# Attention stage: deeper score lookahead, later placement of the row-maximum transpose and the second-bank copy-out, and row DMAs moved to the GpSimd queue

A Trainium2 kernel in raw Bass, reviewed for correctness before it was run.

## The reference

~~~python
import numpy as np
import jax
import jax.numpy as jnp
def _softmax(x, axis=-1):
    return jax.nn.softmax(x, axis=axis)
def _gelu(x):
    return jax.nn.gelu(x, approximate=True)
def _silu(x):
    return jax.nn.silu(x)
def _sigmoid(x):
    return jax.nn.sigmoid(x)
def _layernorm(x, axis=-1, eps=1e-05):
    m = jnp.mean(x, axis=axis, keepdims=True)
    v = jnp.var(x, axis=axis, keepdims=True)
    return (x - m) / jnp.sqrt(v + eps)
def _scatter_add(tgt, idx, src, axis=0):
    return tgt.at[idx].add(src)
def _segment_sum(src, seg, n):
    return jax.ops.segment_sum(src, seg, n)
kernel_name = 'mk_sandwich_d1_jaxref_r4_72d827'
def setup_inputs(seed: int=0):
    np.random.seed(seed)
    _w = jnp.asarray
    def _L0_attn_setup():
        import jax, jax.numpy as jnp
        import numpy as np
        D_MODEL = 256
        NUM_HEADS = 16
        D_H = D_MODEL // NUM_HEADS
        BATCH, SEQ = (4, 512)
        key = jax.random.key(seed)
        kx, kq, kk, kv, ko = jax.random.split(key, 5)
        sigma = (2.0 / (D_MODEL + D_MODEL)) ** 0.5
        def trunc(k):
            return jax.random.truncated_normal(k, -3.0, 3.0, (D_MODEL, D_MODEL), dtype=jnp.float32) * sigma
        return {'x': jax.random.normal(kx, (BATCH, SEQ, D_MODEL), dtype=jnp.float32), 'Wq': trunc(kq), 'Wk': trunc(kk), 'Wv': trunc(kv), 'Wo': trunc(ko)}
    _L0_attn_in = _L0_attn_setup()
    def _L0_ffn_setup():
        import jax, jax.numpy as jnp
        import numpy as np
        ALPHA = 1.702
        LIMIT = 7.0
        TOP_K = 2
        key = jax.random.key(seed)
        ks = jax.random.split(key, 4)
        B, S, H, E, I = (2, 256, 256, 8, 512)
        return {'hidden_states': jax.random.normal(ks[0], (B, S, H), jnp.float32), 'router_weight': jax.random.normal(ks[1], (E, H), jnp.float32), 'router_bias': jnp.zeros((E,), jnp.float32), 'gate_up_proj': jax.random.normal(ks[2], (E, H, 2 * I), jnp.float32) * 0.02, 'gate_up_bias': jnp.zeros((E, 2 * I), jnp.float32), 'down_proj': jax.random.normal(ks[3], (E, I, H), jnp.float32) * 0.02, 'down_bias': jnp.zeros((E, H), jnp.float32)}
    _L0_ffn_in = _L0_ffn_setup()
    _d = {'L0_attn_x': _L0_attn_in['x'], 'L0_attn_Wq': _L0_attn_in['Wq'], 'L0_attn_Wk': _L0_attn_in['Wk'], 'L0_attn_Wv': _L0_attn_in['Wv'], 'L0_attn_Wo': _L0_attn_in['Wo'], 'L0_ffn_router_weight': _L0_ffn_in['router_weight'], 'L0_ffn_router_bias': _L0_ffn_in['router_bias'], 'L0_ffn_gate_up_proj': _L0_ffn_in['gate_up_proj'], 'L0_ffn_gate_up_bias': _L0_ffn_in['gate_up_bias'], 'L0_ffn_down_proj': _L0_ffn_in['down_proj'], 'L0_ffn_down_bias': _L0_ffn_in['down_bias']}
    _x0 = _d['L0_attn_x']
    _d['L0_attn_x'] = jax.random.normal(jax.random.fold_in(jax.random.key(seed), 1), (8, 1024, 256), dtype=_x0.dtype)
    del _x0
    return _d
def reference(L0_attn_x, L0_attn_Wq, L0_attn_Wk, L0_attn_Wv, L0_attn_Wo, L0_ffn_router_weight, L0_ffn_router_bias, L0_ffn_gate_up_proj, L0_ffn_gate_up_bias, L0_ffn_down_proj, L0_ffn_down_bias):
    def _L0_attn_ref(x, Wq, Wk, Wv, Wo):
        import jax, jax.numpy as jnp
        import numpy as np
        D_MODEL = 256
        NUM_HEADS = 16
        D_H = D_MODEL // NUM_HEADS
        BATCH, SEQ = (4, 512)
        B, S, D = x.shape
        H, Dh = (NUM_HEADS, D_H)
        q = jnp.einsum('oi,bsi->bso', Wq, x)
        k = jnp.einsum('oi,bsi->bso', Wk, x)
        v = jnp.einsum('oi,bsi->bso', Wv, x)
        q = q.reshape(B, S, H, Dh).transpose(0, 2, 1, 3)
        k = k.reshape(B, S, H, Dh).transpose(0, 2, 1, 3)
        v = v.reshape(B, S, H, Dh).transpose(0, 2, 1, 3)
        scale = 1.0 / jnp.sqrt(jnp.asarray(Dh, dtype=x.dtype))
        score = jnp.einsum('bhnd,bhmd->bhnm', q, k) * scale
        causal = jnp.tril(jnp.ones((S, S), dtype=bool))
        score = jnp.where(causal, score, -jnp.inf)
        attn = jax.nn.softmax(score, axis=-1)
        out = jnp.einsum('bhnm,bhmd->bhnd', attn, v)
        out = out.transpose(0, 2, 1, 3).reshape(B, S, D)
        return jnp.einsum('oi,bsi->bso', Wo, out)
    def _L0_ffn_ref(hidden_states, router_weight, router_bias, gate_up_proj, gate_up_bias, down_proj, down_bias):
        import jax, jax.numpy as jnp
        import numpy as np
        ALPHA = 1.702
        LIMIT = 7.0
        TOP_K = 2
        B, S, H = hidden_states.shape
        E, _, two_I = gate_up_proj.shape
        I = two_I // 2
        flat = hidden_states.reshape(B * S, H)
        logits = flat @ router_weight.T + router_bias
        scores = jax.nn.softmax(logits, axis=-1)
        topk_w, topk_idx = jax.lax.top_k(scores, TOP_K)
        gu = jnp.einsum('th,ehn->ten', flat, gate_up_proj) + gate_up_bias
        gate = jnp.minimum(gu[..., :I], LIMIT)
        up = jnp.clip(gu[..., I:], -LIMIT, LIMIT)
        glu = gate * jax.nn.sigmoid(gate * ALPHA)
        act = (up + 1.0) * glu
        down = jnp.einsum('tei,eih->teh', act, down_proj) + down_bias
        gathered = jnp.take_along_axis(down, topk_idx[:, :, None], axis=1)
        out = (gathered * topk_w[:, :, None]).sum(axis=1)
        return out.reshape(B, S, H)
    x = L0_attn_x
    x = x + _layernorm(_L0_attn_ref(_layernorm(x, axis=-1), L0_attn_Wq, L0_attn_Wk, L0_attn_Wv, L0_attn_Wo), axis=-1)
    x = x + _layernorm(_L0_ffn_ref(_layernorm(x, axis=-1), L0_ffn_router_weight, L0_ffn_router_bias, L0_ffn_gate_up_proj, L0_ffn_gate_up_bias, L0_ffn_down_proj, L0_ffn_down_bias), axis=-1)
    return x
_drawn_inputs = setup_inputs
def setup_inputs(seed=0):
    import zlib
    import numpy as np
    out = dict(_drawn_inputs(seed))
    spreads = {'L0_ffn_router_bias': (0.0, 0.486),
     'L0_ffn_gate_up_bias': (0.0, 0.1),
     'L0_ffn_down_bias': (0.0, 0.1)}
    factors = {}
    for name, (base, spread) in spreads.items():
        noise = np.random.default_rng([zlib.crc32(name.encode()), seed]).standard_normal(out[name].shape)
        drawn = base * np.exp(spread * noise) if base else spread * noise
        out[name] = jnp.asarray(drawn.astype(out[name].dtype))
    for name, factor in factors.items():
        out[name] = (out[name] * factor).astype(out[name].dtype)
    return out
~~~

## The kernel before

This version passed the check below.

Parts that the change does not touch are left out, as marked.

~~~python
from contextlib import ExitStack
import concourse.bass as bass
from concourse import mybir
ALU = mybir.AluOpType
ACT = mybir.ActivationFunctionType
AX = mybir.AxisListType
F32 = mybir.dt.float32
BF16 = mybir.dt.bfloat16
I32 = mybir.dt.int32
U32 = mybir.dt.uint32
P = 128
QUAD = 32
B, S, D = 8, 1024, 256
T = B * S
H, DH = 16, 16
KT = D // P
HALF = 512
NB = HALF // P
SB = S // P
PARTS = 3
E, I = 8, 512
TOPK = 2
EPS = 1e-5
SCALE = DH ** -0.5
ALPHA, LIMIT = 1.702, 7.0
MASKED = -1.0e30
ROWS = 6 * DH
ROWS_M = ROWS + 2
REGION = T + P
TILES = T * TOPK // P + E
DUMMY = E * REGION
SPARE = 12
ENTRIES = TILES + 4
def first_stage(nc, x, wq_t, wk_t, wv_t, qk_parts, v_aug, ident):
    STORES = 4 * PARTS + 1
    with ExitStack() as ctx:
        def sb(name, shape, dt=F32):
            return ctx.enter_context(nc.sbuf_tensor(name, shape, dt))
        def sem(name):
            return ctx.enter_context(nc.semaphore(name))
# ... lines 41 to 48 left out
        rstd = sb("a_rstd", [P, NB])
        xn_t = sb("xn_t", [P, 2, KT, HALF])
        rest = sb("rest", [P, 2, HALF])
        parts = sb("parts", [P, 2, PARTS, 4, HALF], BF16)
        vout = sb("vout", [P, 2, H, NB, 2 * DH])
        ps_t = ctx.enter_context(nc.psum_tensor("ps_t", [P, KT, HALF], F32))
        ps_m = ctx.enter_context(nc.psum_tensor("ps_m", [P, 4, HALF], F32))
        ps_v = ctx.enter_context(nc.psum_tensor("ps_v", [P, NB, D], F32))
# ... lines 57 to 65 left out
        qk_t = qk_parts.rearrange("(b m h) w z d (u t) -> b u z w m h d t", b=B, m=2, u=2)
        block = ctx.enter_context(nc.Block())
        @block.sync
        def _(sp):
            for j, w in enumerate((wq_t, wk_t)):
# ... lines 71 to 79 left out
            for u in range(2):
                sp.dma_start(xin[:, u], x_t[0, u]).then_inc(x_in[u], 16)
            with sp.Fori(0, B - 1) as b:
                for u in range(2):
                    sp.wait_ge(xn_ready, b * 2 + u + 1)
# ... lines 85 to 88 left out
            for u in range(2):
                sp.wait_ge(out_done[u], (B + 1) * STORES * 16)
        @block.vector
        def _(dve):
            dve.memset(vout[:], 1.0).then_inc(ones, 1)
            dve.sem_inc(rest1, 4)
            with dve.Fori(0, B) as b:
                for u in range(2):
                    n = b * 2 + u
# ... lines 98 to 113 left out
                    for m in range(4):
# ... lines 115 to 117 left out
                        dve.tensor_tensor(rest[:, m % 2], ps_m[:, m], parts[:, u, 0, m], ALU.subtract).then_inc(rest1, 1)
        @block.scalar
        def _(act):
            act.wait_ge(ones, 1)
            for u in range(2):
                act.sem_inc(out_done[u], STORES * 16)
            act.sem_inc(v_ready, 1)
            with act.Fori(0, B) as b:
                for u in range(2):
                    n = b * 2 + u
# ... lines 128 to 140 left out
                    act.activation(vout[:, u, :, :, 0:DH], ps_v[:].rearrange("p c (h d) -> p h c d", d=DH),
                                   ACT.Copy).then_inc(v_ready, 1)
        @block.gpsimd
        def _(pool):
            pool.sem_inc(part3, 2)
            with pool.Fori(0, B) as b:
                for u in range(2):
                    for m in range(4):
                        k = (b * 2 + u) * 4 + m
                        pool.wait_ge(part2, k + 1)
                        pool.tensor_tensor(parts[:, u, 2, m], rest[:, m % 2], parts[:, u, 1, m],
                                           ALU.subtract).then_inc(part3, 1)
        @block.tensor
        def _(pe):
            pe.wait_ge(weights_in, 48)
            with pe.Fori(0, B) as b:
                for u in range(2):
                    n = b * 2 + u
                    pe.wait_ge(xn_ready, n + 1)
                    for k in range(KT):
                        for c in range(NB):
                            last = pe.transpose(ps_t[:, k, c * P:(c + 1) * P], xn[:, u, c, k * P:(k + 1) * P], ident)
                    last.then_inc(xt_ps, 1)
                    pe.wait_ge(xt_ready, n + 1)
                    for m in range(4):
                        pe.wait_ge(rest1, n * 4 + m + 1)
                        for k in range(KT):
                            last = pe.matmul(ps_m[:, m], w_qk[:, k, m * P:(m + 1) * P], xn_t[:, u, k],
                                             start=(k == 0), stop=(k == KT - 1))
                        last.then_inc(qk_ps, 1)
                    pe.wait_ge(v_ready, n + 1)
                    for c in range(NB):
                        for k in range(KT):
                            last = pe.matmul(ps_v[:, c], xn_t[:, u, k, c * P:(c + 1) * P], w_v[:, k],
                                             start=(k == 0), stop=(k == KT - 1))
                    last.then_inc(v_ps, 1)
def attention_stage(nc, qk_parts, v_aug, o_t, ident_b, mask_qk, mask_kq):
    HEADS, QUADS = B * H, B * H // 4
    SETS, AHEAD = 3, 5
    MAXC = [(i, k0, min(HALF, (i + 1) * P - k0)) for i in range(SB) for k0 in range(0, (i + 1) * P, HALF)]
    EXPC = [(j, q0 := max(j * P, bank * HALF), (bank + 1) * HALF - q0)
            for bank in range(2) for j in range(SB) if j * P < (bank + 1) * HALF]
    NM, NE = len(MAXC), len(EXPC)
    RS, RE, RP = 3, 3, 12
    LOOP = QUADS // SETS
    with ExitStack() as ctx:
        def sb(name, shape, dt=F32):
            return ctx.enter_context(nc.sbuf_tensor(name, shape, dt))
        def sem(name):
            return ctx.enter_context(nc.semaphore(name))
        qs = sb("qs", [P, SETS * 4, S], BF16)
        ks = sb("ks", [P, SETS * 4, S], BF16)
        vs = sb("vs", [P, SETS * 4, SB, 2 * DH])
        cmax = sb("cmax", [P, 2, NM])
        rmax = sb("rmax", [P, 2, SB])
        mpart = sb("mpart", [P, 2, SB], BF16)
        mrow = sb("mrow", [2 * SB, P], BF16)
        pw = sb("pw", [P, RP, HALF])
        ot = sb("ot", [P, S])
        ps_s = ctx.enter_context(nc.psum_tensor("ps_s", [P, RS, HALF], F32))
        ps_e = ctx.enter_context(nc.psum_tensor("ps_e", [P, RE, HALF], F32))
        ps_o = ctx.enter_context(nc.psum_tensor("ps_o", [P, S], F32))
        loads = [sem(f"loads{s}") for s in range(SETS * 4)]
        rows_in = [sem(f"rows_in{s}") for s in range(SETS * 4)]
        ones = sem("b_ones")
        s_scores, s_cmax = sem("s_scores"), sem("s_cmax")
        s_rmax, s_mhi, s_mlo = sem("s_rmax"), sem("s_mhi"), sem("s_mlo")
        rows_ps, rows_sb = sem("rows_ps"), sem("rows_sb")
        e_scores, e_done = sem("e_scores"), sem("e_done")
        pv_done = sem("pv_done")
        o_copied = [sem(f"o_copied{k}") for k in range(2)]
        o_out = sem("o_out")
        rows_tile = ps_s[0:2 * SB, RS - 1, 0:P // 2].bitcast(BF16)
        first_bank = sum(q0 < HALF for j, q0, w in EXPC)
        first_out = 6
        def head(i, u, d):
            far = u * 4 + d
            return far % (SETS * 4), i + far // (SETS * 4)
        block = ctx.enter_context(nc.Block())
        @block.sync
        def _(sp):
            def load(n, slot):
                at = 0
                for z, often in ((0, 3), (1, 2), (2, 1)):
                    rows = slice(at, at + often * DH)
                    sp.dma_start(qs[rows, slot], qk_parts[n, 0, z:z + 1].broadcast_to([often, DH, S])).then_inc(loads[slot], 16)
                    sp.dma_start(ks[rows, slot], qk_parts[n, 1, 0:often]).then_inc(loads[slot], 16)
                    at += often * DH
                sp.dma_start(vs[:, slot], v_aug[n]).then_inc(loads[slot], 16)
            def rows(n, slot):
                sp.wait_ge(rows_sb, n + 1)
                sp.dma_start(qs[ROWS:ROWS_M, slot], mrow[:]).then_inc(rows_in[slot], 16)
            def turn(i, u, refill=True, more=True):
                quad = i * SETS + u
                if more:
                    for d in range(4, 8):
                        rows(quad * 4 + d, head(i, u, d)[0])
                for k in range(2):
                    sp.wait_ge(o_copied[k], quad + 2)
                sp.dma_start(o_t[quad], ot[:]).then_inc(o_out, 16)
                if refill:
                    for d in range(4):
                        load((quad + SETS) * 4 + d, u * 4 + d)
            for n in range(SETS * 4):
                load(n, n)
            for n in range(4):
                rows(n, n)
            with sp.Fori(0, LOOP - 1) as i:
                for u in range(SETS):
                    turn(i, u)
            for quad in range((LOOP - 1) * SETS, QUADS):
                turn(quad // SETS, quad % SETS, refill=quad + SETS < QUADS, more=quad + 1 < QUADS)
            sp.wait_ge(o_out, (QUADS + 1) * 16)
        @block.vector
        def _(dve):
            dve.memset(ks[ROWS:ROWS_M], -1.0).then_inc(ones, 1)
            for k in range(2):
                dve.sem_inc(o_copied[k], 1)
            dve.sem_inc(o_out, 16)
            def maxima(h, par, rows=True, left=None, after=None):
                for c, (i, k0, w) in enumerate(MAXC):
                    if c == 2 and rows:
                        dve.wait_ge(rows_ps, h)
                        if left is not None:
                            dve.wait_ge(*left)
                        dve.tensor_copy(mrow[:], rows_tile).then_inc(rows_sb, 1)
                    dve.wait_ge(s_scores, h * NM + c + 1)
                    dst = rmax[:, par, i:i + 1] if i < NB else cmax[:, par, c:c + 1]
                    dve.reduce_max(dst, ps_s[:, c % RS, 0:w], AX.X).then_inc(s_cmax, 1)
                    if after:
                        after(c)
                dve.wait_ge(s_cmax, (h + 1) * NM)
                dve.reduce_max(rmax[:, par, NB:SB], cmax[:, par, NB:NM].rearrange("p (i k) -> p i k", k=2), AX.X).then_inc(s_rmax, 1)
                dve.wait_ge(s_rmax, h + 1)
                dve.tensor_copy(mpart[:, 0], rmax[:, par]).then_inc(s_mhi, 1)
                dve.wait_ge(s_mhi, h + 1)
                dve.tensor_tensor(mpart[:, 1], rmax[:, par], mpart[:, 0], ALU.subtract).then_inc(s_mlo, 1)
            def turn(i, u, heads=4):
                quad = i * SETS + u
                def first_bank_out(c=first_out):
                    if c == first_out:
                        dve.wait_ge(pv_done, quad * NE + first_bank + RP // 4)
                        dve.wait_ge(o_out, quad * 16 + 16)
                        dve.tensor_copy(ot[:, 0:HALF], ps_o[:, 0:HALF]).then_inc(o_copied[0], 1)
                for d in range(AHEAD, AHEAD + heads):
                    slot, times = head(i, u, d - 2)
                    maxima(quad * 4 + d, d % 2, left=(rows_in[slot], (times + 1) * 16),
                           after=first_bank_out if d == AHEAD + 1 else None)
                if heads < 2:
                    first_bank_out()
                if 0 < heads < 4:
                    dve.wait_ge(rows_ps, HEADS)
                    slot, times = head(i, u, AHEAD + heads - 2)
                    dve.wait_ge(rows_in[slot], (times + 1) * 16)
                    dve.tensor_copy(mrow[:], rows_tile).then_inc(rows_sb, 1)
                dve.wait_ge(pv_done, (quad + 1) * NE + RP // 4)
                dve.tensor_copy(ot[:, HALF:S], ps_o[:, HALF:S]).then_inc(o_copied[1], 1)
            for h in range(AHEAD):
                maxima(h, h % 2, rows=(h > 0), left=(rows_in[h - 2], 16) if h >= 2 else None)
            with dve.Fori(0, LOOP) as i:
                for u in range(SETS):
                    turn(i, u)
            for quad in range(LOOP * SETS, QUADS):
                turn(quad // SETS, quad % SETS, heads=max(0, min(4, HEADS - quad * 4 - AHEAD)))
        @block.scalar
        def _(act):
            act.preload_act_table(ACT.Exp)
            act.sem_inc(e_done, RE)
            def turn(i, u):
                quad = i * SETS + u
                for c, (j, q0, w) in enumerate(EXPC):
                    act.wait_ge(pv_done, quad * NE + c + 1)
                    for s in range(4):
                        g = c * 4 + s
                        act.wait_ge(e_scores, quad * NE * 4 + g + 1)
                        act.activation(pw[:, g % RP, 0:w], ps_e[:, g % RE, 0:w], ACT.Exp, scale=SCALE).then_inc(e_done, 1)
            with act.Fori(0, LOOP) as i:
                for u in range(SETS):
                    turn(i, u)
            for quad in range(LOOP * SETS, QUADS):
                turn(quad // SETS, quad % SETS)
        @block.tensor
        def _(pe):
            pe.sem_inc(pv_done, RP // 4)
            pe.wait_ge(ones, 1)
            def max_scores(h, slot, c, first=False):
                i, k0, w = MAXC[c]
                if c == 2 and not first:
                    pe.wait_ge(s_mlo, h)
                    pe.wait_ge(s_cmax, h * NM)
                    pe.transpose(rows_tile, mpart[:].rearrange("p z i -> p (z i)"), ident_b).then_inc(rows_ps, 1)
                    pe.wait_ge(rows_sb, h)
                elif not (first and c < RS):
                    pe.wait_ge(s_cmax, h * NM + c - RS + 1)
                masked = k0 + w == (i + 1) * P
                last = pe.matmul(ps_s[:, c % RS, 0:w], qs[0:ROWS, slot, i * P:(i + 1) * P], ks[0:ROWS, slot, k0:k0 + w],
                                 start=True, stop=not masked)
                if masked:
                    last = pe.matmul(ps_s[:, c % RS, w - P:w], ident_b, mask_qk, start=False, stop=True)
                last.then_inc(s_scores, 1)
            def exp_scores(quad, slot, c, s):
                j, q0, w = EXPC[c]
                g = c * 4 + s
                pe.wait_ge(e_done, quad * NE * 4 + g + 1)
                masked = q0 == j * P
                last = pe.matmul(ps_e[:, g % RE, 0:w], ks[0:ROWS_M, slot, j * P:(j + 1) * P], qs[0:ROWS_M, slot, q0:q0 + w],
                                 start=True, stop=not masked)
                if masked:
                    last = pe.matmul(ps_e[:, g % RE, 0:P], ident_b, mask_kq, start=False, stop=True)
                last.then_inc(e_scores, 1)
            def weigh(quad, u, c):
                j, q0, w = EXPC[c]
                pe.wait_ge(e_done, quad * NE * 4 + c * 4 + 4 + RE)
                for s in range(4):
                    last = pe.matmul(ps_o[s * QUAD:(s + 1) * QUAD, q0:q0 + w], vs[:, u * 4 + s, j], pw[:, (c * 4 + s) % RP, 0:w],
                                     start=(j == 0), stop=(c + 1 in (first_bank, NE)))
                last.then_inc(pv_done, 1)
            def turn(i, u, heads=4, more=True):
                quad = i * SETS + u
                for c in range(NE):
                    for s in range(4):
                        d, m = divmod(c * 4 + s, NM)
                        if d < heads:
                            slot, times = head(i, u, AHEAD + d)
                            if m == 0:
                                pe.wait_ge(loads[slot], (times + 1) * 7 * 16)
                            max_scores(quad * 4 + AHEAD + d, slot, m)
                        elif d == heads and m == 2 and 0 < heads < 4:
                            pe.wait_ge(s_mlo, HEADS)
                            pe.transpose(rows_tile, mpart[:].rearrange("p z i -> p (z i)"), ident_b).then_inc(rows_ps, 1)
                        if c + 1 < NE:
                            exp_scores(quad, u * 4 + s, c + 1, s)
                        elif more:
                            slot, times = head(i, u, 4 + s)
                            pe.wait_ge(rows_in[slot], (times + 1) * 16)
                            exp_scores(quad + 1, slot, 0, s)
                    if c in (0, first_bank):
                        pe.wait_ge(o_copied[c // first_bank], quad + 1)
                    weigh(quad, u, c)
            for h in range(AHEAD):
                pe.wait_ge(loads[h], 7 * 16)
                for c in range(NM):
                    max_scores(h, h, c, first=(h == 0))
            for s in range(4):
                pe.wait_ge(rows_in[s], 16)
                exp_scores(0, s, 0, s)
            with pe.Fori(0, LOOP) as i:
                for u in range(SETS):
                    turn(i, u)
            for quad in range(LOOP * SETS, QUADS):
                turn(quad // SETS, quad % SETS, heads=max(0, min(4, HEADS - quad * 4 - AHEAD)), more=quad + 1 < QUADS)
class Marks:
    def __init__(self, sem, start):
# ... lines 394 to 399 left out
def output_stage(nc, x, o_t, rden, wo_t, router_t, router_bias, x1, xs, consts, kept):
    STEPS = 2 * B
    CHAIN_A, CHAIN_B = 3, 13
    slots_all, weights_all, base, table = kept
    iota_e = consts["iota_e"]
    with ExitStack() as ctx:
        def sb(name, shape, dt=F32):
            return ctx.enter_context(nc.sbuf_tensor(name, shape, dt))
        def sem(name):
            return ctx.enter_context(nc.semaphore(name))
# ... lines 410 to 413 left out
        rd = sb("rd", [P, S])
        o_in = sb("o_in", [P, 2, KT, HALF])
        rd_in = sb("rd_in", [P, 2, KT, HALF])
        on = sb("on", [P, KT, HALF])
        xin = sb("c_xin", [P, 2, NB, D])
        y = sb("c_y", [P, NB, D])
        x1_sb = sb("x1_sb", [P, 2, NB, D])
        h = sb("c_h", [P, 2, NB, D])
        h_t = sb("h_t", [P, KT, HALF])
        stats = sb("c_stats", [P, 2, NB, 6])
        mv = sb("c_mv", [P, 2, NB, 2])
# ... lines 425 to 456 left out
        ps_w = ctx.enter_context(nc.psum_tensor("ps_w", [P, 2, NB, D], F32))
        ps_t = ctx.enter_context(nc.psum_tensor("c_ps_t", [P, KT, HALF], F32))
        ps_r = ctx.enter_context(nc.psum_tensor("ps_r", [P, HALF], F32))
        ps_k = ctx.enter_context(nc.psum_tensor("ps_k", [P, HALF], F32))
# ... lines 461 to 476 left out
        ps_kv = ps_k[:, 0:NB * E].rearrange("p (c e) -> p c e", e=E)
        block = ctx.enter_context(nc.Block())
        @block.sync
        def _(sp):
            sp.dma_start(den[:], den_v).then_inc(den_in, 16)
# ... lines 482 to 487 left out
            def load(b, u):
                for t in range(KT):
                    sp.dma_start(o_in[:, u, t], o_v[b, u, t, 0]).then_inc(loads[u], 16)
                    sp.dma_start(rd_in[:, u, t], rd_v[b, u, t].unsqueeze(1).broadcast_to([H // KT, DH, HALF])).then_inc(loads[u], 16)
                sp.dma_start(xin[:, u], x_v[b, u]).then_inc(loads[u], 16)
            def store(b, u):
                sp.wait_ge(x1_ready, b * 2 + u + 1)
                sp.dma_start(x1_v[b, u], x1_sb[:, u]).then_inc(stored[u], 16)
            for u in range(2):
                load(0, u)
            with sp.Fori(0, B - 1) as b:
                for u in range(2):
                    store(b, u)
# ... lines 501 to 503 left out
            for u in range(2):
                sp.wait_ge(stored[u], (B + 1) * 16)
        @block.vector
        def _(dve):
            for e in range(E):
# ... lines 509 to 556 left out
            def place(n, u, mark):
# ... lines 558 to 575 left out
                dve.tensor_copy(slot_i[:, u], slot_f[:].rearrange("p c k -> p (c k)")).then_inc(slots_ready, 1)
            def turn(n, u, ahead=None, before=True):
                a, r = Marks(chain_a, n * CHAIN_A), Marks(chain_b, (n - 1) * CHAIN_B)
                dve.wait_ge(w_ps, n + 1)
                if ahead is not None:
                    normalise(n + 1, ahead, 1 - u)
                moments(a, lambda c: ps_w[:, u, c], 0)
# ... lines 583 to 596 left out
            normalise(0, 0, 0)
            turn(0, 0, ahead=0, before=False)
            with dve.Fori(0, B - 1) as b:
                turn(b * 2 + 1, 1, ahead=b + 1)
                turn(b * 2 + 2, 0, ahead=b + 1)
            turn(STEPS - 1, 1)
            mark = Marks(chain_b, (STEPS - 1) * CHAIN_B)
            choose(STEPS - 1, mark)
            place(STEPS - 1, 1, mark)
            dve.wait_ge(chain_b, STEPS * CHAIN_B)
            dve.tensor_scalar(zero_at[:], base, consts["row"], None, ALU.add).then_inc(zero_at_ready, 1)
            mark = Marks(chain_b, STEPS * CHAIN_B)
            mark.on(dve.tensor_tensor(count[:], base, consts["region"], ALU.subtract))
# ... lines 610 to 638 left out
            mark.on(dve.tensor_tensor(slots_all[:].rearrange("p t k -> p (t k)"), slots_f[:], off[:], ALU.subtract))
            mark.on(dve.tensor_scalar(table[:, 1], entry[:, 1], float(E - 1), None, ALU.min))
        @block.scalar
        def _(act):
            act.preload_act_table(ACT.Exp)
            with act.Fori(0, STEPS) as n:
                act.wait_ge(t_ps, n + 1)
                act.activation(h_t[:], ps_t[:], ACT.Copy).then_inc(t_ready, 1)
                act.wait_ge(ex_in, n + 1)
                act.activation(ex[:], diff[:], ACT.Exp).then_inc(ex_ready, 1)
        @block.gpsimd
        def _(pool):
            def root(n, k):
# ... lines 652 to 655 left out
            def scatter(n, u, half):
# ... lines 657 to 659 left out
                for k in range(half * NB, half * NB + NB):
                    pool.indirect_dma_start(out=xs, out_offset=bass.IndirectOffsetOnAxis(slot_i[:, u, k:k + 1], 0),
                                            in_=h[:, u, k // TOPK], in_offset=None).then_inc(scattered[u], 16)
            def turn(n, u, done=None, before=True):
                root(n, 0)
                if done is not None:
                    scatter(n - 2, u, 1)
                root(n, 1)
                if done is not None:
                    pool.wait_ge(scattered[u], done * NB * TOPK * 16)
                pool.sem_inc(h_free, 1)
                if before:
                    scatter(n - 1, 1 - u, 0)
            turn(0, 0, before=False)
            turn(1, 1)
            with pool.Fori(0, B - 1) as b:
                turn(b * 2 + 2, 0, done=b + 1)
                turn(b * 2 + 3, 1, done=b + 1)
            scatter(STEPS - 2, 0, 1)
            for half in range(2):
# ... lines 680 to 682 left out
            for e in range(E):
                pool.indirect_dma_start(out=xs, out_offset=bass.IndirectOffsetOnAxis(zero_at[:, e:e + 1], 0),
                                        in_=zeros[:, 0], in_offset=None).then_inc(zeros_out, 16)
            for k in range(SPARE // NB):
                pool.dma_start(xs[DUMMY + k * NB * P:DUMMY + (k + 1) * NB * P, :].rearrange("(c p) d -> p c d", p=P),
# ... lines 688 to 690 left out
            pool.wait_ge(zeros_out, (E + SPARE // NB) * 16)
        @block.tensor
        def _(pe):
            pe.wait_ge(weights_in, 48)
# ... lines 695 to 700 left out
            def rank(n):
                pe.wait_ge(sel_ready, n + 1)
                for c in range(NB + 1):
                    for f in range(min(c, NB)):
                        last = pe.matmul(ps_k[:, c * E:(c + 1) * E], consts["ones_b"], sel[:, f], start=(f == 0),
                                         stop=(c == NB and f == NB - 1))
                    if c < NB:
                        last = pe.matmul(ps_k[:, c * E:(c + 1) * E], consts["before_b"], sel[:, c], start=(c == 0), stop=True)
                last.then_inc(k_ps, 1)
            def route(n, u):
# ... lines 711 to 719 left out
                last.then_inc(r_ps, 1)
            def turn(n, u, ahead=True, before=True):
                if ahead:
                    project(n + 1, 1 - u)
# ... lines 724 to 726 left out
            project(0, 0)
            turn(0, 0, before=False)
            with pe.Fori(0, B - 1) as b:
                turn(b * 2 + 1, 1)
                turn(b * 2 + 2, 0)
            turn(STEPS - 1, 1, ahead=False)
            rank(STEPS - 1)
def expert_stage(nc, xs, ys, gate_up, down, gate_up_bias, down_bias, bias_parts, consts, table):
    KI = I // P
    with ExitStack() as ctx:
        def sb(name, shape, dt=F32):
            return ctx.enter_context(nc.sbuf_tensor(name, shape, dt))
        def sem(name):
            return ctx.enter_context(nc.semaphore(name))
# ... lines 741 to 744 left out
        NBIAS = E * 2 * I // P
# ... lines 746 to 757 left out
        ps_g = ctx.enter_context(nc.psum_tensor("ps_g", [P, 2, 2, I], F32))
        ps_x = ctx.enter_context(nc.psum_tensor("ps_x", [P, KT, P], F32))
        ps_h = ctx.enter_context(nc.psum_tensor("ps_h", [P, I], F32))
        ps_y = ctx.enter_context(nc.psum_tensor("ps_y", [P, 2, HALF], F32))
# ... lines 762 to 768 left out
        ys_t = ys.rearrange("(i u p) d -> i u p d", u=2, p=P)
        block = ctx.enter_context(nc.Block())
        @block.sync
        def _(sp):
            sp.dma_start(b_in[0:NBIAS], gate_up_bias.rearrange("e (a p) -> (e a) p", p=P)).then_inc(bias_in, 16)
# ... lines 774 to 787 left out
            for z in range(PARTS):
                flat = bias_parts[:, z]
                sp.dma_start(b_gu[QUAD * z:QUAD * z + 1], flat[0:NBIAS]).then_inc(b_back, 16)
                sp.dma_start(b_dn[QUAD * z:QUAD * z + 1], flat[NBIAS:]).then_inc(b_back, 16)
            with sp.Fori(0, TILES // 2) as i:
                j = i * 2
                for u in range(2):
# ... lines 795 to 798 left out
            for u in range(2):
                sp.wait_ge(y_out[u], (TILES // 2 + 1) * 16)
                sp.wait_ge(x_in[u], (TILES // 2 + 1) * 16)
        @block.vector
        def _(dve):
            for u in range(2):
# ... lines 805 to 813 left out
            dve.tensor_tensor(b_part[:, 2], b_rest[:], b_part[:, 1], ALU.subtract).then_inc(b_split, 1)
            with dve.Fori(0, TILES // 2) as i:
                j = i * 2
                for u in range(2):
                    n = j + u
                    dve.wait_ge(gu_ps, 2 * n + 1)
                    dve.tensor_scalar(gate[:, u], ps_g[:, u, 0], LIMIT, None, ALU.min).then_inc(gate_ready, 1)
                    dve.wait_ge(gu_ps, 2 * n + 2)
                    dve.tensor_scalar(up[:, u], ps_g[:, u, 1], LIMIT, -LIMIT, ALU.min, ALU.max).then_inc(up_ready, 1)
# ... lines 823 to 826 left out
                    dve.tensor_tensor(act_h[:, u], mid[:, u], sig[:, u], ALU.mult).then_inc(act_ready, 1)
        @block.scalar
        def _(act):
            act.preload_act_table(ACT.Sigmoid)
            def rows(n, u):
                act.wait_ge(xt_ps, n + 1)
                act.activation(x_t[:, u], ps_x[:], ACT.Copy).then_inc(xt_ready, 1)
            rows(0, 0)
            rows(1, 1)
            with act.Fori(0, TILES // 2) as i:
                j = i * 2
                for u in range(2):
# ... lines 839 to 842 left out
                    act.activation(h_t[:, u], ps_h[:], ACT.Copy).then_inc(ht_ready, 1)
                    rows(n + 2, u)
                    act.wait_ge(y_ps, n + 1)
                    act.wait_ge(y_out[u], i * 16 + 16)
                    act.activation(y[:, u], ps_y[:, u, 0:D], ACT.Copy).then_inc(y_ready, 1)
        @block.gpsimd
        def _(pool):
            pool.memset(b_gu[:], 0.0).then_inc(b_zero, 1)
            pool.memset(b_dn[:], 0.0).then_inc(b_zero, 1)
            pool.sem_inc(b_zero, 1)
        @block.tensor
        def _(pe):
            def gate_up_of(n, u, first=False):
                e = pe.value_load(table[0:1, 1, bass.ds(n, 1)], min_val=0, max_val=E - 1)
                if not first:
                    pe.wait_ge(up_ready, n)
                pe.wait_ge(xt_ready, n + 1)
                for half in range(2):
                    for k in range(KT):
                        pe.matmul(ps_g[:, u, half], x_t[:, u, k], w_gu[:, bass.ds(e, 1), k, half * I:(half + 1) * I], start=(k == 0), stop=False)
                    pe.matmul(ps_g[:, u, half], consts["ones_b"][0:3 * QUAD], b_gu[0:3 * QUAD, bass.ds(e, 1), half * I:(half + 1) * I],
                              start=False, stop=True).then_inc(gu_ps, 1)
            pe.wait_ge(x_in[0], 16)
            for k in range(KT):
# ... lines 867 to 869 left out
            pe.wait_ge(b_back, 2 * PARTS * 16)
            gate_up_of(0, 0, first=True)
            pe.wait_ge(x_in[1], 16)
            for k in range(KT):
                last = pe.transpose(ps_x[:, k], xin[:, 1, k * P:(k + 1) * P], consts["ident"])
            last.then_inc(xt_ps, 1)
            with pe.Fori(0, TILES // 2) as i:
                j = i * 2
                for u in range(2):
# ... lines 879 to 890 left out
                    for k in range(KI):
                        pe.matmul(ps_y[:, u, 0:D], h_t[:, u, k * P:(k + 1) * P], w_dn[:, bass.ds(e, 1), k], start=(k == 0), stop=False)
                    pe.matmul(ps_y[:, u, 0:D], consts["ones_b"][0:3 * QUAD], b_dn[0:3 * QUAD, bass.ds(e, 1)],
                              start=False, stop=True).then_inc(y_ps, 1)
def combine_stage(nc, ys, x1, out, consts, slots_all, weights_all):
    with ExitStack() as ctx:
        def sb(name, shape, dt=F32):
            return ctx.enter_context(nc.sbuf_tensor(name, shape, dt))
        def sem(name):
            return ctx.enter_context(nc.semaphore(name))
        CHAIN = 4
        rows = sb("rows", [P, 2, NB * TOPK, D])
        slot_i = sb("e_slot_i", [P, 2, NB * TOPK], I32)
        x1_in = sb("x1_in", [P, 2, NB, D])
        first = sb("first", [P, NB, D])
        both = sb("both", [P, NB, D])
        normed = sb("normed", [P, NB, D])
# ... lines 908 to 920 left out
        out_v = out.rearrange("b (u c p) d -> b u p c d", u=2, p=P)
        block = ctx.enter_context(nc.Block())
        @block.sync
        def _(sp):
            for u in range(2):
                sp.dma_start(x1_in[:, u], x1_v[0, u]).then_inc(x1_loaded[u], 16)
            def store(b, u):
                sp.wait_ge(res_ready, b * 2 + u + 1)
                sp.dma_start(out_v[b, u], res[:, u]).then_inc(out_done[u], 16)
            with sp.Fori(0, B - 1) as b:
                for u in range(2):
                    store(b, u)
# ... lines 933 to 935 left out
            for u in range(2):
                sp.wait_ge(out_done[u], (B + 1) * 16)
        @block.gpsimd
        def _(pool):
            def gather(n, u):
                for k in range(NB * TOPK):
                    pool.indirect_dma_start(out=rows[:, u, k], out_offset=None, in_=ys,
                                            in_offset=bass.IndirectOffsetOnAxis(slot_i[:, u, k:k + 1], 0)).then_inc(gathered[u], 16)
            def slots(n, u, turn):
                pool.tensor_copy(slot_i[:, u], slots_all[:, bass.ds(n * NB, NB)].rearrange("p c k -> p (c k)")).then_inc(slots_now[u], 1)
            def norm_rest(n):
# ... lines 947 to 950 left out
            for u in range(2):
                slots(u, u, 0)
                pool.wait_ge(slots_now[u], 1)
                gather(u, u)
            with pool.Fori(0, B - 1) as b:
                for u in range(2):
                    n = b * 2 + u
# ... lines 958 to 962 left out
            for u in range(2):
                norm_rest(2 * (B - 1) + u)
        @block.vector
        def _(dve):
            for u in range(2):
                dve.sem_inc(out_done[u], 16)
            with dve.Fori(0, B) as b:
                for u in range(2):
                    n = b * 2 + u
                    mark = Marks(chain, n * CHAIN)
                    dve.wait_ge(gathered[u], (b + 1) * NB * TOPK * 16)
                    for c in range(NB):
                        last = dve.tensor_scalar(first[:, c], rows[:, u, 2 * c], weights_all[:, bass.ds(n * NB + c, 1), 0], None, ALU.mult)
                    mark.on(last)
                    mark.wait(dve)
# ... lines 978 to 999 left out
def ffn_attention_kernel(nc, x, wq_t, wk_t, wv_t, wo_t, router_t, router_bias, gate_up, gate_up_bias, down, down_bias,
                         const32, const16, out):
    def scratch(name, shape, dt=F32):
        return nc.dram_tensor(name, shape, dt, kind="Internal").ap()
# ... lines 1004 to 1011 left out
    with ExitStack() as ctx:
        def sb(name, shape, dt=F32):
            return ctx.enter_context(nc.sbuf_tensor(name, shape, dt))
# ... lines 1015 to 1021 left out
        consts_in = ctx.enter_context(nc.semaphore("consts_in"))
# ... lines 1023 to 1044 left out
COLUMNS = (("ident", P), ("iota_e", E), ("row", 1), ("region", E), ("tile_at", ENTRIES), ("tile", ENTRIES),
# ... lines 1046 to 1061 left out
def kernel(L0_attn_x, L0_attn_Wq, L0_attn_Wk, L0_attn_Wv, L0_attn_Wo, L0_ffn_router_weight, L0_ffn_router_bias,
# ... lines 1063 to 1076 left out
    for name, a in arrays.items():
        given["in_" + name] = np.ascontiguousarray(a)
        args.append(nc.dram_tensor("in_" + name, given["in_" + name].shape, mybir.dt.from_np(given["in_" + name].dtype),
                                   kind="ExternalInput").ap())
    args.append(nc.dram_tensor("out_x", (B, S, D), F32, kind="ExternalOutput").ap())
# ... lines 1082 to 1084 left out
~~~

## The change

The change aims to remove stalls from the attention stage. The row-maximum pass runs six heads ahead instead of five. The transpose of the packed maxima moves from in front of score chunk 2 to just behind chunk 4, into columns 384 to 447 of the third score bank, so TensorE no longer stops for a round trip through VectorE. VectorE copies the transposed rows out before chunk 5, and TensorE waits for that copy only before chunk 8. The copy-out of the second output bank moves into the next quad's first head, and the small row DMAs get the GpSimd queue so that they do not queue behind loads and stores.

~~~diff
--- before.py
+++ after.py
@@ -175,15 +175,16 @@
                                              start=(k == 0), stop=(k == KT - 1))
                     last.then_inc(v_ps, 1)
 def attention_stage(nc, qk_parts, v_aug, o_t, ident_b, mask_qk, mask_kq):
     HEADS, QUADS = B * H, B * H // 4
-    SETS, AHEAD = 3, 5
+    SETS, AHEAD = 3, 6
     MAXC = [(i, k0, min(HALF, (i + 1) * P - k0)) for i in range(SB) for k0 in range(0, (i + 1) * P, HALF)]
     EXPC = [(j, q0 := max(j * P, bank * HALF), (bank + 1) * HALF - q0)
             for bank in range(2) for j in range(SB) if j * P < (bank + 1) * HALF]
     NM, NE = len(MAXC), len(EXPC)
     RS, RE, RP = 3, 3, 12
     LOOP = QUADS // SETS
+    TURN_AT, ROWS_AT, FREE_AT = 4, 5, 8
     with ExitStack() as ctx:
         def sb(name, shape, dt=F32):
             return ctx.enter_context(nc.sbuf_tensor(name, shape, dt))
         def sem(name):
@@ -209,11 +210,11 @@
         e_scores, e_done = sem("e_scores"), sem("e_done")
         pv_done = sem("pv_done")
         o_copied = [sem(f"o_copied{k}") for k in range(2)]
         o_out = sem("o_out")
-        rows_tile = ps_s[0:2 * SB, RS - 1, 0:P // 2].bitcast(BF16)
+        rows_tile = ps_s[0:2 * SB, RS - 1, 3 * P:3 * P + P // 2].bitcast(BF16)
         first_bank = sum(q0 < HALF for j, q0, w in EXPC)
-        first_out = 6
+        first_out, second_out = 6, 2
         def head(i, u, d):
             far = u * 4 + d
             return far % (SETS * 4), i + far // (SETS * 4)
         block = ctx.enter_context(nc.Block())
@@ -226,41 +227,43 @@
                     sp.dma_start(qs[rows, slot], qk_parts[n, 0, z:z + 1].broadcast_to([often, DH, S])).then_inc(loads[slot], 16)
                     sp.dma_start(ks[rows, slot], qk_parts[n, 1, 0:often]).then_inc(loads[slot], 16)
                     at += often * DH
                 sp.dma_start(vs[:, slot], v_aug[n]).then_inc(loads[slot], 16)
-            def rows(n, slot):
-                sp.wait_ge(rows_sb, n + 1)
-                sp.dma_start(qs[ROWS:ROWS_M, slot], mrow[:]).then_inc(rows_in[slot], 16)
-            def turn(i, u, refill=True, more=True):
+            def turn(i, u, refill=True):
                 quad = i * SETS + u
-                if more:
-                    for d in range(4, 8):
-                        rows(quad * 4 + d, head(i, u, d)[0])
                 for k in range(2):
                     sp.wait_ge(o_copied[k], quad + 2)
                 sp.dma_start(o_t[quad], ot[:]).then_inc(o_out, 16)
                 if refill:
                     for d in range(4):
                         load((quad + SETS) * 4 + d, u * 4 + d)
             for n in range(SETS * 4):
                 load(n, n)
-            for n in range(4):
-                rows(n, n)
             with sp.Fori(0, LOOP - 1) as i:
                 for u in range(SETS):
                     turn(i, u)
             for quad in range((LOOP - 1) * SETS, QUADS):
-                turn(quad // SETS, quad % SETS, refill=quad + SETS < QUADS, more=quad + 1 < QUADS)
+                turn(quad // SETS, quad % SETS, refill=quad + SETS < QUADS)
             sp.wait_ge(o_out, (QUADS + 1) * 16)
+        @block.gpsimd
+        def _(pool):
+            def rows(n, slot):
+                pool.wait_ge(rows_sb, n + 1)
+                pool.dma_start(qs[ROWS:ROWS_M, slot], mrow[:]).then_inc(rows_in[slot], 16)
+            with pool.Fori(0, LOOP) as i:
+                for d in range(SETS * 4):
+                    rows(i * SETS * 4 + d, d)
+            for n in range(LOOP * SETS * 4, HEADS):
+                rows(n, n % (SETS * 4))
         @block.vector
         def _(dve):
             dve.memset(ks[ROWS:ROWS_M], -1.0).then_inc(ones, 1)
             for k in range(2):
                 dve.sem_inc(o_copied[k], 1)
             dve.sem_inc(o_out, 16)
             def maxima(h, par, rows=True, left=None, after=None):
                 for c, (i, k0, w) in enumerate(MAXC):
-                    if c == 2 and rows:
+                    if c == ROWS_AT and rows:
                         dve.wait_ge(rows_ps, h)
                         if left is not None:
                             dve.wait_ge(*left)
                         dve.tensor_copy(mrow[:], rows_tile).then_inc(rows_sb, 1)
@@ -274,35 +277,43 @@
                 dve.wait_ge(s_rmax, h + 1)
                 dve.tensor_copy(mpart[:, 0], rmax[:, par]).then_inc(s_mhi, 1)
                 dve.wait_ge(s_mhi, h + 1)
                 dve.tensor_tensor(mpart[:, 1], rmax[:, par], mpart[:, 0], ALU.subtract).then_inc(s_mlo, 1)
-            def turn(i, u, heads=4):
+            def second_bank_out(quad):
+                dve.wait_ge(pv_done, (quad + 1) * NE + RP // 4)
+                dve.tensor_copy(ot[:, HALF:S], ps_o[:, HALF:S]).then_inc(o_copied[1], 1)
+            def turn(i, u, heads=4, first=False):
                 quad = i * SETS + u
+                if heads < 1:
+                    second_bank_out(quad - 1)
+                def last_quad_out(c):
+                    if c == second_out and not first:
+                        second_bank_out(quad - 1)
                 def first_bank_out(c=first_out):
                     if c == first_out:
                         dve.wait_ge(pv_done, quad * NE + first_bank + RP // 4)
                         dve.wait_ge(o_out, quad * 16 + 16)
                         dve.tensor_copy(ot[:, 0:HALF], ps_o[:, 0:HALF]).then_inc(o_copied[0], 1)
                 for d in range(AHEAD, AHEAD + heads):
                     slot, times = head(i, u, d - 2)
                     maxima(quad * 4 + d, d % 2, left=(rows_in[slot], (times + 1) * 16),
-                           after=first_bank_out if d == AHEAD + 1 else None)
+                           after={AHEAD: last_quad_out, AHEAD + 1: first_bank_out}.get(d))
                 if heads < 2:
                     first_bank_out()
                 if 0 < heads < 4:
                     dve.wait_ge(rows_ps, HEADS)
                     slot, times = head(i, u, AHEAD + heads - 2)
                     dve.wait_ge(rows_in[slot], (times + 1) * 16)
                     dve.tensor_copy(mrow[:], rows_tile).then_inc(rows_sb, 1)
-                dve.wait_ge(pv_done, (quad + 1) * NE + RP // 4)
-                dve.tensor_copy(ot[:, HALF:S], ps_o[:, HALF:S]).then_inc(o_copied[1], 1)
             for h in range(AHEAD):
                 maxima(h, h % 2, rows=(h > 0), left=(rows_in[h - 2], 16) if h >= 2 else None)
-            with dve.Fori(0, LOOP) as i:
-                for u in range(SETS):
+            turn(0, 0, first=True)
+            with dve.Fori(0, LOOP - 1) as i:
+                for u in range(1, SETS + 1):
                     turn(i, u)
-            for quad in range(LOOP * SETS, QUADS):
+            for quad in range((LOOP - 1) * SETS + 1, QUADS):
                 turn(quad // SETS, quad % SETS, heads=max(0, min(4, HEADS - quad * 4 - AHEAD)))
+            second_bank_out(QUADS - 1)
         @block.scalar
         def _(act):
             act.preload_act_table(ACT.Exp)
             act.sem_inc(e_done, RE)
@@ -324,21 +335,21 @@
             pe.sem_inc(pv_done, RP // 4)
             pe.wait_ge(ones, 1)
             def max_scores(h, slot, c, first=False):
                 i, k0, w = MAXC[c]
-                if c == 2 and not first:
-                    pe.wait_ge(s_mlo, h)
-                    pe.wait_ge(s_cmax, h * NM)
-                    pe.transpose(rows_tile, mpart[:].rearrange("p z i -> p (z i)"), ident_b).then_inc(rows_ps, 1)
+                if not (first and c < RS):
+                    pe.wait_ge(s_cmax, h * NM + c - RS + 1)
+                if c == FREE_AT and not first:
                     pe.wait_ge(rows_sb, h)
-                elif not (first and c < RS):
-                    pe.wait_ge(s_cmax, h * NM + c - RS + 1)
                 masked = k0 + w == (i + 1) * P
                 last = pe.matmul(ps_s[:, c % RS, 0:w], qs[0:ROWS, slot, i * P:(i + 1) * P], ks[0:ROWS, slot, k0:k0 + w],
                                  start=True, stop=not masked)
                 if masked:
                     last = pe.matmul(ps_s[:, c % RS, w - P:w], ident_b, mask_qk, start=False, stop=True)
                 last.then_inc(s_scores, 1)
+                if c == TURN_AT and not first:
+                    pe.wait_ge(s_mlo, h)
+                    pe.transpose(rows_tile, mpart[:].rearrange("p z i -> p (z i)"), ident_b).then_inc(rows_ps, 1)
             def exp_scores(quad, slot, c, s):
                 j, q0, w = EXPC[c]
                 g = c * 4 + s
                 pe.wait_ge(e_done, quad * NE * 4 + g + 1)
@@ -364,9 +375,9 @@
                             slot, times = head(i, u, AHEAD + d)
                             if m == 0:
                                 pe.wait_ge(loads[slot], (times + 1) * 7 * 16)
                             max_scores(quad * 4 + AHEAD + d, slot, m)
-                        elif d == heads and m == 2 and 0 < heads < 4:
+                        elif d == heads and m == TURN_AT and 0 < heads < 4:
                             pe.wait_ge(s_mlo, HEADS)
                             pe.transpose(rows_tile, mpart[:].rearrange("p z i -> p (z i)"), ident_b).then_inc(rows_ps, 1)
                         if c + 1 < NE:
                             exp_scores(quad, u * 4 + s, c + 1, s)
~~~

## The check

The check is the build for the chip, then a run in the instruction-level simulator with its race detector on. The run must end, and the outputs must be finite and agree with the reference within bounds. The ways it can end:

A. it passes
B. a data race: two accesses to the same memory (SBUF, PSUM or DRAM) that nothing orders, a PSUM bank conflict among them
C. a semaphore race: a wait that different increments can meet, or an increment or clear that is not ordered with a wait and can change what the wait sees
D. deadlock or hang: instructions wait on each other for ever, whether the build finds the cycle, the simulator stops, or the run times out
E. NaN or inf turns up in an output or on the way
F. wrong values: finite, but they differ from the reference by more than the check allows
G. a read of memory that was never written or still holds another tile's data, or an access out of bounds
H. the build refuses the kernel: no space, an operand or instruction that the hardware rules do not allow, or a check of the builder such as low-precision accumulation
I. the chip stops the program with an error

## The review, before the run

Numbers first. `HEADS`=128, `QUADS`=32, `LOOP`=10 and `NM`=`NE`=12. The `MAXC` widths are 128, 256, 384, 512, 512, 128, 512, 256, 512, 384, 512, 512. With `RS`=3, bank 2 of `ps_s` holds chunks 2 (w=384), 5 (w=128), 8 and 11 (w=512).

**Least trust: `rows_tile` in bank 2 of `ps_s`.** It occupies partitions 0:16, words 384:448. Chunk 2 uses words 0:384 and chunk 5 uses words 0:128, so no bytes overlap. But the bank and quadrant are shared, and the Trainium skill's PSUM page says two engines may not touch one bank × quadrant at the same time, even at disjoint columns.

- **Transpose against the chunk 2 reduction.** Before chunk 4, PE waits `s_cmax >= h*NM + 4 - 3 + 1`, so only chunks 0 and 1 of head h are reduced. The added wait `pe.wait_ge(s_mlo, h)` concerns head h-1, which VectorE finished before chunk 0. Nothing makes the transpose wait for `dve.reduce_max(dst, ps_s[:, c % RS, 0:w], AX.X)` at c=2. PE may write bank 2, quadrant 0, while VectorE reads it. This is also the likely timing: the reduction of chunk 1 releases PE into chunk 4 just as VectorE turns to chunk 2.
- **Row copy against the chunk 5 matmul.** VectorE does `dve.tensor_copy(mrow[:], rows_tile)` after reducing chunk 4 and before waiting for chunk 5's scores. PE's chunk 5 matmul into bank 2 needs only `s_cmax >= h*NM+3`, meaning chunk 2 is reduced. The `rows_sb` wait comes at `FREE_AT`=8. So the chunk 5 matmul and the copy are unordered in the same bank.

The old code waited `s_cmax >= h*NM` before the transpose and `rows_sb >= h` before chunk 2's matmul, which closed both windows. The new waits protect bytes only. The first exposure is head 1, in the prologue.

**Checked and found safe:**
- Bytes of `rows_tile`: chunk 8 (w=512) waits for `rows_sb >= h`. Chunk 2 follows the reduction of the previous head's chunk 11.
- Accumulation bits: chunk 2's group has stopped before the transpose, and chunk 5 begins with `start=True`.
- `mpart`: it is rewritten at the end of `maxima(h)`, after VectorE waited `rows_ps >= h` at chunk 5.
- `mrow`: each copy from h=2 on waits on `rows_in` of head h-2, and the final copy waits on head 126.
- Counts: `rows_ps` is 127+1=128, and `rows_sb` is 5+122+1=128. Pool issues 120+8 row DMAs.
- VectorE turns: quad 0, then 1..27, then 28..31 with heads 4, 4, 2, 0. PE gives the same heads. `turn(i, 3)` wraps correctly through `head`.
- `qs` rows 96:98: the earlier user of the slot is twelve heads back. Its exponentials passed `e_done` before the transpose that leads to this DMA.
- `o_copied[1]`: `second_bank_out(quad-1)` needs only PE's finished previous turn and three score chunks. PE needs it at `weigh(quad, 4)`. There is no cycle.
- `ot`: `first_bank_out` waits `o_out >= quad*16+16`, and this quad's second half is written later still.
- Refill: loads for quad+3 start after `second_bank_out(quad)` at d=0 of turn quad+1. PE first needs them at d=2 of that turn.
- Parity: `AHEAD`=6 keeps `d % 2` equal to the head's parity.
- Row readiness: row 4q+7 is transposed at index 28 (c=7), and PE wants it at c=11.
- Numerics are unchanged. The Pool DMA keeps the old shapes and dtype.

The remaining doubt is whether the detector judges PSUM by bank or by bytes. By bytes this version would pass.

Chances: A 14%, B 78%, C 2%, D 2%, E 0.5%, F 1%, G 1%, H 1%, I 0.5%.

Forecast: B

## The result

The version failed with a data race.

~~~text
PsumBankConflict: PSUM bank conflict (core 0): PE WRITE(ps_s) and the earlier DVE READ(ps_s) both use PSUM bank 2, partitions 0-31, and nothing orders them: the earlier instruction is DVE instruction #309 and engine PE is only synchronized with DVE instructions through #308. Two engines may not access one 2048-byte PSUM bank within the same 32-partition quadrant at the same time, reads included and whether or not their bytes overlap (here partitions 0-127 on DVE and 0-15 on PE): the bank is one single-ported RAM per partition and the hardware does not arbitrate. On trn2 the NEFF runs to completion and NRT reports TRAINIUM_NC_ERROR_TYPE_PSUM_COLLISION (NRT_EXEC_COMPLETED_WITH_ERR, code 1004), a colliding read can return corrupted data and a colliding Activation or DVE write is mostly dropped; measured for every pairing of a PE write, an Activation read or write and a DVE read or write in one block, clean across quadrants and across banks. Order the two with a semaphore wait, or put them on different banks. (neuron-cc's scheduler fences such pairs, in a pass concourse does not run; Tile serializes the accesses to each PSUM bank.)
Prior Instruction I-1319 : DVE TensorReduce wait:S[s_scores]>=15 out=[dt.float32@rmax_set+10:[[16, 128], [1, 1]]] in=[dt.float32@ps_s_set+1024:[[1536, 128], [1, 384]]] op=AluOpType.max axis=AxisListType.X  update:S[s_cmax]++1
Current Instruction I-3765 :  PE Matmult wait:S[s_mlo]>=1 out=[dt.bfloat16@ps_s_set+2816:[[3072, 16], [1, 128]]] in=[dt.bfloat16@c16_set:[[640, 128], [1, 128]], dt.bfloat16@mpart_set:[[16, 128], [1, 16]]] start_tensor_calc=True stop_tensor_calc=True is_transpose=True tile_size=(128, 32) tile_position=(0, 0)  update:S[rows_ps]++1
~~~

## The repair

A later version passed the same check. Against the failing version:

~~~diff
--- before.py
+++ after.py
@@ -177,47 +177,48 @@
 def attention_stage(nc, qk_parts, v_aug, o_t, ident_b, mask_qk, mask_kq):
     HEADS, QUADS = B * H, B * H // 4
     SETS, AHEAD = 3, 6
     MAXC = [(i, k0, min(HALF, (i + 1) * P - k0)) for i in range(SB) for k0 in range(0, (i + 1) * P, HALF)]
     EXPC = [(j, q0 := max(j * P, bank * HALF), (bank + 1) * HALF - q0)
             for bank in range(2) for j in range(SB) if j * P < (bank + 1) * HALF]
     NM, NE = len(MAXC), len(EXPC)
     RS, RE, RP = 3, 3, 12
     LOOP = QUADS // SETS
-    TURN_AT, ROWS_AT, FREE_AT = 4, 5, 8
+    TURN_AT = RS + 1
     with ExitStack() as ctx:
         def sb(name, shape, dt=F32):
             return ctx.enter_context(nc.sbuf_tensor(name, shape, dt))
         def sem(name):
             return ctx.enter_context(nc.semaphore(name))
         qs = sb("qs", [P, SETS * 4, S], BF16)
         ks = sb("ks", [P, SETS * 4, S], BF16)
         vs = sb("vs", [P, SETS * 4, SB, 2 * DH])
         cmax = sb("cmax", [P, 2, NM])
         rmax = sb("rmax", [P, 2, SB])
         mpart = sb("mpart", [P, 2, SB], BF16)
         mrow = sb("mrow", [2 * SB, P], BF16)
         pw = sb("pw", [P, RP, HALF])
         ot = sb("ot", [P, S])
+        pad = sb("b_pad", [P, 2])
         ps_s = ctx.enter_context(nc.psum_tensor("ps_s", [P, RS, HALF], F32))
         ps_e = ctx.enter_context(nc.psum_tensor("ps_e", [P, RE, HALF], F32))
         ps_o = ctx.enter_context(nc.psum_tensor("ps_o", [P, S], F32))
         loads = [sem(f"loads{s}") for s in range(SETS * 4)]
         rows_in = [sem(f"rows_in{s}") for s in range(SETS * 4)]
-        ones = sem("b_ones")
+        ones, carried = sem("b_ones"), sem("b_carried")
         s_scores, s_cmax = sem("s_scores"), sem("s_cmax")
         s_rmax, s_mhi, s_mlo = sem("s_rmax"), sem("s_mhi"), sem("s_mlo")
         rows_ps, rows_sb = sem("rows_ps"), sem("rows_sb")
         e_scores, e_done = sem("e_scores"), sem("e_done")
         pv_done = sem("pv_done")
         o_copied = [sem(f"o_copied{k}") for k in range(2)]
         o_out = sem("o_out")
-        rows_tile = ps_s[0:2 * SB, RS - 1, 3 * P:3 * P + P // 2].bitcast(BF16)
+        rows_tile = ps_s[0:2 * SB, RS - 1, 0:P // 2].bitcast(BF16)
         first_bank = sum(q0 < HALF for j, q0, w in EXPC)
         first_out, second_out = 6, 2
         def head(i, u, d):
             far = u * 4 + d
             return far % (SETS * 4), i + far // (SETS * 4)
         block = ctx.enter_context(nc.Block())
         @block.sync
         def _(sp):
             def load(n, slot):
@@ -242,33 +243,36 @@
                 for u in range(SETS):
                     turn(i, u)
             for quad in range((LOOP - 1) * SETS, QUADS):
                 turn(quad // SETS, quad % SETS, refill=quad + SETS < QUADS)
             sp.wait_ge(o_out, (QUADS + 1) * 16)
         @block.gpsimd
         def _(pool):
             def rows(n, slot):
                 pool.wait_ge(rows_sb, n + 1)
+                pool.wait_ge(carried, n + 1)
+                pool.tensor_tensor(pad[:, 1:2], pad[:, 0:1], pad[:, 0:1], ALU.add).then_inc(carried, 1)
                 pool.dma_start(qs[ROWS:ROWS_M, slot], mrow[:]).then_inc(rows_in[slot], 16)
+            pool.memset(pad[:, 0:1], 0.0).then_inc(carried, 1)
             with pool.Fori(0, LOOP) as i:
                 for d in range(SETS * 4):
                     rows(i * SETS * 4 + d, d)
             for n in range(LOOP * SETS * 4, HEADS):
                 rows(n, n % (SETS * 4))
         @block.vector
         def _(dve):
             dve.memset(ks[ROWS:ROWS_M], -1.0).then_inc(ones, 1)
             for k in range(2):
                 dve.sem_inc(o_copied[k], 1)
             dve.sem_inc(o_out, 16)
             def maxima(h, par, rows=True, left=None, after=None):
                 for c, (i, k0, w) in enumerate(MAXC):
-                    if c == ROWS_AT and rows:
+                    if c == TURN_AT and rows:
                         dve.wait_ge(rows_ps, h)
                         if left is not None:
                             dve.wait_ge(*left)
                         dve.tensor_copy(mrow[:], rows_tile).then_inc(rows_sb, 1)
                     dve.wait_ge(s_scores, h * NM + c + 1)
                     dst = rmax[:, par, i:i + 1] if i < NB else cmax[:, par, c:c + 1]
                     dve.reduce_max(dst, ps_s[:, c % RS, 0:w], AX.X).then_inc(s_cmax, 1)
                     if after:
                         after(c)
@@ -332,28 +336,29 @@
                 turn(quad // SETS, quad % SETS)
         @block.tensor
         def _(pe):
             pe.sem_inc(pv_done, RP // 4)
             pe.wait_ge(ones, 1)
             def max_scores(h, slot, c, first=False):
                 i, k0, w = MAXC[c]
                 if not (first and c < RS):
                     pe.wait_ge(s_cmax, h * NM + c - RS + 1)
-                if c == FREE_AT and not first:
+                if c == TURN_AT + 1 and not first:
                     pe.wait_ge(rows_sb, h)
                 masked = k0 + w == (i + 1) * P
                 last = pe.matmul(ps_s[:, c % RS, 0:w], qs[0:ROWS, slot, i * P:(i + 1) * P], ks[0:ROWS, slot, k0:k0 + w],
                                  start=True, stop=not masked)
                 if masked:
                     last = pe.matmul(ps_s[:, c % RS, w - P:w], ident_b, mask_qk, start=False, stop=True)
                 last.then_inc(s_scores, 1)
                 if c == TURN_AT and not first:
                     pe.wait_ge(s_mlo, h)
+                    pe.wait_ge(s_cmax, h * NM + RS)
                     pe.transpose(rows_tile, mpart[:].rearrange("p z i -> p (z i)"), ident_b).then_inc(rows_ps, 1)
             def exp_scores(quad, slot, c, s):
                 j, q0, w = EXPC[c]
                 g = c * 4 + s
                 pe.wait_ge(e_done, quad * NE * 4 + g + 1)
                 masked = q0 == j * P
                 last = pe.matmul(ps_e[:, g % RE, 0:w], ks[0:ROWS_M, slot, j * P:(j + 1) * P], qs[0:ROWS_M, slot, q0:q0 + w],
                                  start=True, stop=not masked)
                 if masked:
~~~

## Which parts matter

Each of these was run through the same check:

- only the part of the repair at lines 201 to 201 (from `ps_s = ctx.enter_context(nc.psum_tensor("ps_s", [P, RS, HALF], F32))`) of the failing version: failed with a data race, as before
- only the part of the repair at lines 206 to 214 (from `ones = sem("b_ones")`) of the failing version: failed with a data race, as before
- only the part of the repair at lines 265 to 265 (from `if c == ROWS_AT and rows:`) of the failing version: failed with a data race, as before
- only the part of the repair at lines 341 to 351 (from `if c == FREE_AT and not first:`) of the failing version: passed the check

## Why

The failing lines are the transpose placed behind score chunk 4 and the waits around it. `rows_tile` lies in `ps_s[0:2 * SB, RS - 1, 3 * P:3 * P + P // 2]`, which is bank 2, partitions 0-15. With `RS` = 3 the same bank holds score chunks 2, 5, 8 and 11.

**The two instructions.** VectorE waits `h * NM + c + 1` on `s_scores` before each chunk's reduction. With `NM` = 12, the message's `s_scores>=15` is head 1, chunk 2. Its input starts at word 1024, the start of bank 2, with 384 words per partition. The PE instruction waits `s_mlo>=1`, so it is head 1's transpose. Its output at bf16 offset 2816 is word 1408, which is 1024 + 384. The bytes are disjoint, but bank and quadrant are shared.

**Why nothing orders them.** Before chunk 4 of head 1, PE waits `s_cmax >= 12 + 4 - 3 + 1 = 14`, so only chunks 0 and 1 are known to be reduced. It then issues chunk 4, passes `pe.wait_ge(s_mlo, h)`, which concerns head 0's maxima, and transposes. The reduction of chunk 2 would raise `s_cmax` to 15, and PE does not wait for that before the transpose. This fits "only synchronized with DVE instructions through #308", with the chunk 2 reduction at #309.

The old version waited `pe.wait_ge(s_cmax, h * NM)` before a transpose placed ahead of chunk 2's matmul. Every earlier read of bank 2 was then finished. The change moved the transpose behind chunk 4's matmul, where chunk 2's reduction may not have finished, without a matching wait.

**A second window, by the code.** VectorE copies `rows_tile` after reducing chunk 4. Chunk 5's matmul into bank 2 needs only `s_cmax >= h*12 + 3`, and `pe.wait_ge(rows_sb, h)` comes at chunk 8. That matmul and the copy are unordered too. The message shows only the first pair.

**What removes it.** The part at lines 341 to 351 alone passed. It contains two changes:
- `pe.wait_ge(s_cmax, h * NM + RS)` before the transpose. For head 1 this is 15, so chunk 2's reduction has finished.
- `if c == TURN_AT + 1 and not first:` in place of `FREE_AT`. PE now waits for the row copy before chunk 5's matmul, not before chunk 8's.

These are real orderings on semaphores raised by the conflicting instructions, so they cure the fault. They add no cycle: VectorE reduces chunk 2 without needing the transpose, and copies the rows before it asks for chunk 5's scores.

**What does not.** The `pad` tensor alone (line 201) failed as before. So did lines 206 to 214 alone, the `carried` semaphore together with `rows_tile` moved back to column 0: the columns were not the cure. Line 265 alone, the VectorE copy moved to chunk 4, also failed. The `TURN_AT = RS + 1` line keeps the value 4. The Pool lines with `carried` and `tensor_tensor` on `pad` were not run alone, but the passing part lacks them, so this check does not need them. Their purpose is not shown.

**Not settled.** The two waits inside the passing part were not run apart. That the `s_cmax` wait alone would leave the chunk 5 conflict, and that the `rows_sb` move alone would leave the reported one, follows from the code and is not run.

## On a chip

Yes, if the two accesses overlap in time: the Trainium skill's PSUM page reports, measured on trn2, that a TensorE write against a VectorE read in one bank and quadrant raises `PSUM_COLLISION`, even at disjoint columns. The run completes with status 1004, and the colliding read, here a row maximum, can return wrong data. How often this kernel's two instructions would overlap on a chip is not shown.

## The review in hindsight

The forecast was right, and so was the place. The deciding step was to count the wait in front of chunk 4, "so only chunks 0 and 1 of head h are reduced", and then to set it against bank 2's list of users, not only against the bytes of `rows_tile`. It also predicted the first exposure at head 1, which the message's `s_scores>=15` and `s_mlo>=1` confirm.

The second window, the row copy against chunk 5's matmul, follows from the code. The tool stopped at the first pair, so no run shows that window by itself, but the passing part closes both. No real flaw stands out. The doubt left open, whether the detector judges by bank or by bytes, is settled by the message's words "whether or not their bytes overlap".

## What to carry to other kernels

When a small PSUM tile shares a bank with a rotating buffer, list every access to that bank and quadrant by any engine and find the wait that orders each cross-engine pair; disjoint columns are no protection. When an instruction moves within a rotation, recount its waits at the new place: here a transpose moved from chunk 2 to behind chunk 4 landed where a reduction in its bank may still be in progress. Check both sides of the borrowed tile: the reader before its write, and the next writer after its read.
